# Attention block, windowed attention, batch norm and a recurrent layer

A Trainium2 kernel in raw Bass, and a series of changes to it. Each change is traced through the code, then its result is given.

Each of four batch entries passes through layer norm, four-head attention with a projection, a GELU layer pair and an eight-head attention over windows of 32 tokens; batch norm and a sigmoid recurrence in eight interleaved steps follow. The two halves of the 1024 tokens lie on partitions 0-63 and 64-127, so many tiles are 128 rows by 512 columns. PE writes its products to the PSUM tensors `T`, `O` and `R`; the scalar engine takes the exponentials and table functions, and the vector engine the sums, maxima and rounding. Windowed attention runs in `STAGES` = 4 rounds of two block pairs per batch entry: `blk_scores`, `blk_den`, `blk_pv` and `blk_out` fill `y1`, and `unify` then sums the heads into `x3`. The engines walk the same `timeline`, and named counting semaphores order the conflicting accesses across engines and the dependent steps on one engine.

## The inputs

The reference program's inputs, by name, type and shape:

~~~text
x: float32 [4, 64, 32, 32]
L0_conv_ln1_w: float32 [64]
L0_conv_ln1_b: float32 [64]
L0_conv_qkv_w: float32 [192, 64]
L0_conv_proj_w: float32 [64, 64]
L0_conv_proj_b: float32 [64]
L0_conv_ln2_w: float32 [64]
L0_conv_ln2_b: float32 [64]
L0_conv_fc1_w: float32 [128, 64]
L0_conv_fc1_b: float32 [128]
L0_conv_fc2_w: float32 [64, 128]
L0_conv_fc2_b: float32 [64]
L1_attn_Wq: float32 [512, 64]
L1_attn_Wk: float32 [512, 64]
L1_attn_Wv: float32 [512, 64]
L1_attn_Wu: float32 [64, 512]
L1_attn_bu: float32 [64]
L1_ffn_W: float32 [64, 64]
L1_ffn_V: float32 [64, 64]
L1_ffn_gamma: float32 [64]
L1_ffn_beta: float32 [64]
~~~

## The kernel

This version passes the check below. Parts that the changes do not touch are left out, as marked.

~~~python
from contextlib import ExitStack
import concourse.bass as bass
from concourse import mybir
F32 = mybir.dt.float32
BF16 = mybir.dt.bfloat16
I32 = mybir.dt.int32
ALU = mybir.AluOpType
ACT = mybir.ActivationFunctionType
AX_X = mybir.AxisListType.X
P = 128
B, C, N = 4, 64, 1024
HALF = N // 2
H0 = 4
HD = C // H0
HP = P // H0
KT = N // P
PARTS = 3
RUNS = (((0, 0), (1, 1)), ((0, 1), (0, 2)), ((1, 0), (2, 0)))
TERMS = sum(len(r) for r in RUNS)
KQ = TERMS * HD
PART_OF_ROW = tuple(sum((tuple(term[q] for term in r) for r in RUNS), ()) for q in range(2))
QT = KT // 2
ROWS = H0 * QT
PIECES = ROWS * 2
UNITS = KT * 2
H1 = 8
W = 32
TQ = 4
TG = HALF // TQ
NG = P // (H1 * TQ)
GU = TG // NG
GK = W + TQ
BLOCKS = HALF // W
BK = 2 * W
BQ = H1 * W
PAD = W - 1
XW = HALF + W
WX_PARTS = B + 1
STAGES = 4
TOKS = 2
PAIRS = BLOCKS // 2
PPS = PAIRS // STAGES
PPT = PAIRS // TOKS
UPS = GU // STAGES
UPB = UPS // 2
RC = HALF // STAGES
GSEL = 2
UPG = GU // GSEL
UQ = NG * TQ
M1_ROWS = GSEL * PARTS * UPG
MASKED = -1e30
L = 8
CH = HALF // L
RUNNERS = 2
BR = B // RUNNERS
COLS = BR * CH
FIRSTS = (6, 0, 0)
WARM = sum(L - first for first in FIRSTS[:-1])
ALL_PASSES = 2 * CH
START_TOL = 2.0 ** -18
GRAM_LIMIT = 4.0
VECTORS = ["ln1_w", "ln1_b", "proj_b", "ln2_w", "ln2_b", "fc1_b", "fc2_b", "attn_b", "gamma", "beta"]
FIRST = {"mean_c": P, "center": P, "vectors": len(VECTORS), "eye": C, "wq": P, "wk": P, "wv": P}
REST = {"ident": P, "mean_all": P, "shift_half": P, "den_select": P, "window_mask": UPB * 2 * GK + P,
        "block_ones": C, "unit_tokens": P, "part_scale": 4, "wproj": C, "wproj_c": P, "wfc1": 2 * P, "wfc2": C, "w_in": P, "v_rec": P}
EARLY = {"w1q": H1 * C, "w1k": H1 * C, "w1v": H1 * C, "w1u": H1 * C, "unit_select": UPG * P}
def layernorm_stages(b, which, i=0):
    return [(n, b, which, i) for n in ("ln_mean", "ln_square", "ln_var", "ln_scale")]
def project_stages(b):
    return [*layernorm_stages(b, 1), ("project", b), ("split", b), ("project_v", b)]
def max_stages(b, half, units, done=0):
    pieces = [("max_piece", b, half, i) for i in range(done, PIECES)]
    per = -(-len(pieces) // (units - 1))
    out = [pieces[i * per:(i + 1) * per] for i in range(units - 1)]
    return out + [[("max_neg", b, half), ("max_rows", b, half), ("max_parts", b, half)]]
def mlp_stages(b):
    return [("den", b), ("den_exp", b), ("o_norm", b, 0), ("o_norm", b, 1), ("proj", b), *layernorm_stages(b, 2), ("fc1", b), ("fc2", b)]
# ... lines 78 to 91 left out
UNIFY_CUT = 3
MAX_UNITS = 7
VALUES_AFTER = 4
MAX_EARLY = 4
FIRST_GAP = 3
COST = {"scores": 1.71, "values": 1.77, "max_piece": 0.62}
def unify_parts(b):
    return 2 if b == B - 1 else 1
def out_stages(b, i):
    return [*layernorm_stages(b, 4, i), ("wx", b, i)]
# ... lines 102 to 121 left out
def rest_stages(b):
    return [*mlp_stages(b), *layernorm_stages(b, 3), *window_stages(b), *out_stages(b, 0)]
# ... lines 124 to 139 left out
ROOM = {"ln_mean": 4.11, "ln_square": 1.1, "ln_var": 2.94, "ln_scale": 1.52, "den": 1.74, "den_exp": 0.55,
# ... lines 141 to 143 left out
LAST_CUT = 1
RELAY_AT = 3
# ... lines 146 to 170 left out
def build(nc, a, out):
    with ExitStack() as ctx:
        def sb(name, shape, dt=F32):
            return ctx.enter_context(nc.sbuf_tensor(name, shape, dt))
        def sem(name):
            return ctx.enter_context(nc.semaphore(name))
# ... lines 177 to 197 left out
        X = sb("X", [P, B, HALF])
# ... lines 199 to 212 left out
        QX = [x[0:KQ + PARTS, :, :, :] for x in QX_all]
        KX = [x[0:KQ + PARTS, :, :, :] for x in KX_all]
        VT = [sb(f"VT{i}", [P, KT, H0, HP]) for i in range(2)]
# ... lines 216 to 228 left out
        hid = o_norm
        x2s = [sb(f"x2_{i}", [P, HALF]) for i in range(2)]
        idle = [x[:, :, :, :].rearrange("p a h n -> p (a h n)").bitcast(F32) for x in (QX_all[B % 2], KX_all[B % 2])]
        last_rlog, last_rden = (idle[0][:, i * 2 * HALF:(i + 1) * 2 * HALF].rearrange("p (a n) -> p a n", a=2) for i in range(2))
        last_rstep = idle[1][:, 0:2 * HALF].rearrange("p (a n) -> p a n", a=2)
        last_ln = {n: idle[i // 2][:, i % 2 * HALF + (i // 2) * 2 * HALF:][:, 0:HALF]
                   for i, n in enumerate(("ln_d", "ln_q", "ln_l", "ln_r"))}
        xh = sb("xh", [P, HALF])
        xp = sb("xp", [P, XW])
        xn = xp[:, PAD:PAD + HALF]
        xbd16 = sb("xbd16", [P, 2, XW], BF16)
        z = sb("z", [P, BLOCKS, H1, W])
        z16 = zs[:, 0:TG * H1 * TQ // 2].bitcast(BF16).rearrange("p (t h q) -> p t h q", h=H1, q=TQ)
        y1 = zs[:, :].rearrange("p (h n) -> p h n", h=H1)
        x_tok = sb("x_tok", [P, PAIRS, P])
        sel = z[:, :, :, :].rearrange("p i h q -> p (i h q)").bitcast(BF16)[:, 0:2 * PARTS * TERMS * C]
        sel = sel.rearrange("p (q r t m) -> p q r t m", q=2, r=PARTS, t=TERMS)
        neg_m1 = sb("neg_m1", [P, GSEL, PARTS, 2 * UPG])
        m1_hi = sb("m1_hi", [PARTS * 2 * UPG, GSEL, P], BF16)
        m1_rest = sb("m1_rest", [PARTS * 2 * UPG, GSEL, P])
        m1_mid = sb("m1_mid", [PARTS * 2 * UPG, GSEL, P], BF16)
        m1_part = sb("m1_part", [M1_ROWS + UQ, GSEL, P], BF16)
        p1 = sb("p1", [P, 2, 2, PPS * BQ])
        x3 = sb("x3", [P, B, HALF])
        wx = sb("wx", [P, L, B, CH])
        ys = probs[:, 0, :, :].rearrange("p a n -> p (a n)").rearrange("p (s b c) -> p s b c", s=L, b=B)
# ... lines 255 to 260 left out
        T = ctx.enter_context(nc.psum_tensor("T", [P, 3, 512], F32))
        O = ctx.enter_context(nc.psum_tensor("O", [P, 512], F32))
        R = ctx.enter_context(nc.psum_tensor("R", [P, 4, 512], F32))
        scratch = nc.dram_tensor("qk_scratch", [B, 2, 2, PARTS, HD, H0, HALF], BF16, kind="Internal").ap()
        names = """x0_in first_in x_in rest_in early_in fills pool_fills unit_sel_done abd_mm gbd_mm abd_done
            ln_ctr ln_sq ln_var ln_log ln_rstd ln_norm
            bias_mm bias_done fold_mm fold_done qk_mm v_mm qk_hi qk_rst qk_mid qk_lo qk_dram qk_in v_copied
            max_mm max_red negmax negmax_t mx_h mx_r mx_m mx_done shift_in
            st_mm exp_done pv_mm o_copied den_mm den_log rden_done den_prod rden_new o_normed proj_mm x1_done
            fc1_mm gelu_done fc2_mm x2_done
            xp_pad xbd_cast z_mm z_copied z_cast tok_mm tok_copied
            sel_zero sel_done lay_mm lay_in lay_in2
            sw_mm sw_max m1_rep m1_t m1_h m1_r m1_m m1_done
            s1_mm p1_exp den1_mm den1_log rden1_done pv1_mm y1_done fin_mm x3_even x3_done
            wx_mm wx_copied bn_part bn_own bn_mm bn_mean bn_shift bn_sq bn_var bn_log bn_rstd bn_a bn_b bn_done
            gram_mm gram_sum gram_share ydiff_m pre_mm y_done ends_mm y0_moved y0_done ydiff_a ydiff_b
            dmax_t flag_a flag_b xpre_mm xy_done xends_mm xy0_done res_done xres_done out_done""".split()
        g = {n: sem(n) for n in names}
        def half_rows(h):
            return slice(h * C, (h + 1) * C)
        def qk_rows(q, half):
            return half_rows(q ^ half)
        def bias_bank(half):
            return (R[:, 3, :], O[:, :])[half]
        timeline = order_of_stages()
        lns = [a for name, *a in timeline if name == "ln_mean"]
        def ln_no(b, which, i=0):
            return lns.index([b, which, i])
        def ln_cols(b, which, i):
            r0, r1 = unify_rounds(b, i) if which == 4 else (0, STAGES)
            return slice(r0 * RC, r1 * RC)
        def ln_in(b, which, i):
            return {1: X[:, b, :], 2: x1[:, :], 3: x2s[b % 2][:, :], 4: x3[:, b, :]}[which][:, ln_cols(b, which, i)]
        def apart(b, which=2):
            return b == B - 1 and which in (2, 3)
        def ln_bufs(b, which, i=0):
            return {n: x[:, ln_cols(b, which, i)] for n, x in (last_ln if apart(b, which) else own_ln).items()}
# ... lines 298 to 307 left out
        def chunks(b, i):
            c = ln_cols(b, 4, i)
            return slice(c.start // L, c.stop // L)
        def wx_bank(b, i):
            return R[:, 2 if i + 1 < unify_parts(b) else 1, :][:, ln_cols(b, 4, i)]
        def ln_dst(b, which, i=0):
            if which < 3:
                return x_ln[:, :]
            if which == 3:
                return xn
            return ln_bufs(b, which, i)["ln_d"] if (b, which) == (B - 2, 4) else xh[:, ln_cols(b, which, i)]
        def pair(b):
            return T[:, 0:2, :] if apart(b) else R[:, 0:2, :]
        def single(b):
            return T[:, 2, :] if apart(b) else R[:, 0, :]
        LAID = 4 * H0 - 1
        QK_READS = sum(len(r) // len({term[q] for term in r}) for r in RUNS for q in range(2))
        def laid(h, n):
            return 4 * h + n
        def lay_bank(q, half):
            return (R[:, half, :] if q else (R[:, 2, :], O[:, :])[half])
        def v_bank(b):
            return R[:, 2 if b < 2 else 0, :]
        def recip_bufs(b):
            return (last_rlog, last_rden, last_rstep) if apart(b) else (rlog[:, :, :], rden[:, :, :], rstep[:, :, :])
        def unify_rounds(b, i):
            return (0, STAGES) if unify_parts(b) == 1 else ((0, UNIFY_CUT), (UNIFY_CUT, STAGES))[i]
        def ring_count(name, b, *rest):
            if name == "scores":
                return "exp_done", (b * UNITS + rest[0]) * H0 + rest[1] + 1
            if name == "max_piece":
                return "max_red", (2 * b + rest[0]) * PIECES + rest[1] + 1
            return "mx_r", 2 * b + rest[0] + 1
        banks = [T[:, 0, :], T[:, 1, :], T[:, 2, :], R[:, 3, :], R[:, 0, :], R[:, 1, :], R[:, 2, :]]
        OWN, LENT = (0, 1, 2), (3, 6)
        ring, ring_free, lent_free, norm_free = {}, {}, {}, []
        def plan_ring():
            shared, owner, turn = (*OWN, 3), {}, {}
            for at, (name, b, *rest) in enumerate((*a, None)[:max(2, len(a))] for a in timeline):
                item = (name, b, *rest)
                if item == ("project_v", 1):
                    shared = range(len(banks))
                    owner[4] = owner[5] = "qk_rst", 4
                    owner[6] = "v_copied", 2
                elif item == ("ln_mean", 2, 1, 0):
                    shared = (*OWN, *LENT)
                    norm_free.extend((owner[4], owner[5]))
                elif name == "blk_scores" and rest == [0]:
                    shared, lent_free[b] = OWN, [owner[i] for i in LENT]
                elif name == "blk_den" and rest == [STAGES - 1]:
                    shared = (*OWN, *LENT)
                    for i in LENT:
                        owner[i], turn[i] = ("p1_exp", STAGES * (b + 1)), at
                if name in ("scores", "max_piece", "max_rows"):
                    i = min(shared, key=lambda i: turn.get(i, -1))
                    ring[item], ring_free[item] = banks[i], owner.get(i)
                    owner[i], turn[i] = ring_count(*item), at
        plan_ring()
        def unify_bank(b, i, half):
            return R[:, (2 if i + 1 < unify_parts(b) else 0) + half, :]
        def s1_bank(b, r):
            return T[:, 0:2, :] if b == B - 1 and r % 2 else R[:, 2:4, :]
        def den1_bank(b, r):
            return R[:, 0:2, :]
        def pv1_bank(b, r):
            return [T[:, 2, :], O[:, :]] if b == B - 1 else [R[:, 0, :], R[:, 1, :]]
        def win_bank(b, r):
            return R[:, 2:4, :] if b == B - 1 and r % 2 == 0 else R[:, 0:2, :]
        def z_banks(b):
            return 4 if b == B - 1 else 2
        def rden1(b, r):
            return last_rden if b == B - 1 and r % 2 else rden[:, :, :]
        def rnn_bank(step, i):
            bank = (T[:, 0, :], T[:, 1, :], T[:, 2, :], R[:, 3, :])[2 * i + step % 2]
            return bank[:, 0:COLS].rearrange("p (b c) -> p b c", b=BR)
        own_ln = {"ln_d": ln_d[:, :], "ln_q": ln_q[:, :], "ln_l": ln_l[:, :], "ln_r": ln_r[:, :]}
        def run(stages):
            for name, *args in timeline:
                if name in stages:
                    stages[name](*args)
        block = ctx.enter_context(nc.Block())
        @block.sync
        def _(sp):
            def load_x(b0, b1, signal):
                for half in range(2):
                    sp.dma_start(X[half_rows(half), b0:b1, :],
                                 a["x"][b0:b1, :, half * HALF:(half + 1) * HALF].rearrange("b c n -> c b n")).then_inc(g[signal], 16)
            load_x(0, 1, "x0_in")
            sp.dma_start(pack["first"][:], a["first"]).then_inc(g["first_in"], 16)
            sp.dma_start(pack["early"], a["early"]).then_inc(g["early_in"], 16)
            sp.dma_start(pack["rest"][:], a["rest"]).then_inc(g["rest_in"], 16)
# ... lines 399 to 421 left out
            def shift_rows(b, half):
                sp.wait_ge(g["mx_done"], 2 * b + half + 1)
                for p in range(PARTS):
                    sp.dma_start(QX[b % 2][KQ + p:KQ + p + 1, half, :, :].rearrange("o h (t n) -> o (h t) n", n=P),
                                 mx_part[p * ROWS:(p + 1) * ROWS, :]).then_inc(g["shift_in"], 16)
            run({"split": relayout, "max_parts": shift_rows})
            def store():
                for half in range(2):
                    sp.dma_start(out[:, :, half * HALF:(half + 1) * HALF].rearrange("b c n -> c b n"),
                                 res[half_rows(half), :, :]).then_inc(g["out_done"], 16)
            sp.wait_ge(g["res_done"], 1)
            store()
# ... lines 434 to 456 left out
        def _(pe):
            mm = nc.tensor.matmul
            def keep_clock(n, src=zeros16, bank=T[:, 2, :]):
                for _ in range(n):
                    mm(bank, src[:, 0:P], src[:, 0:512], start=True, stop=True)
            def ln_mean(b, which, i):
                if which == 1 and b >= 3:
                    pe.wait_ge(g["wx_copied"], b - 2)
                elif which == 1 and b:
                    pe.wait_ge(g["qk_rst"], 2 * b)
                    pe.wait_ge(g["x_in"], 32)
                    if b == 1:
                        pe.wait_ge(g["lay_in"], LAID)
                        pe.wait_ge(g["fold_done"], 3)
                    elif b == 2:
                        for free in norm_free:
# ... lines 473 to 588 left out
            def proj(b):
                for half in range(2):
                    pe.wait_ge(g["o_normed"], 2 * b + half + 1)
                    last = mm(single(b)[half_rows(half), :], t["wproj"], o_norm[:, half, :], start=True, stop=True)
                last.then_inc(g["proj_mm"], 1)
            def fc1(b):
                pe.wait_ge(g["ln_norm"], ln_no(b, 2) + 1)
                for half in range(2):
                    last = mm(pair(b)[:, half, :], t["wfc1"][half_rows(half), half, :], x_ln[half_rows(half), :], start=True, stop=True)
                last.then_inc(g["fc1_mm"], 1)
            def fc2(b):
                pe.wait_ge(g["gelu_done"], b + 1)
                for half in range(2):
                    last = mm(single(b)[half_rows(half), :], t["wfc2"], hid[:, half, :], start=True, stop=True)
                last.then_inc(g["fc2_mm"], 1)
            def keys(b):
                if b == B - 1:
                    keep_clock(3, ones16)
# ... lines 607 to 610 left out
                        pe.wait_ge(g["wx_copied"], b)
                if h >= z_banks(b):
                    pe.wait_ge(g["z_copied"], b * H1 + h - z_banks(b) + 1)
                mm(R[:, h % z_banks(b), :], abd[:, h, :], xn, start=True, stop=True).then_inc(g["z_mm"], 1)
            def tokens(b, r):
                pe.wait_ge(g["z_copied"], b * H1 + H1 - z_banks(b) + 1 + r)
                if r == 0:
                    pe.wait_ge(g["xp_pad"], b + 1)
                for k in range(PPT):
                    i = r * PPT + k
                    for odd in range(2):
                        last = mm(R[half_rows(odd), r, k * P:(k + 1) * P], xp[:, (2 * i + odd) * W:(2 * i + odd) * W + BK], t["ident"],
                                  start=True, stop=True)
                last.then_inc(g["tok_mm"], 1)
            def windows(b, r):
                if r == 0:
                    pe.wait_ge(g["xbd_cast"], b + 1)
                    pe.wait_ge(g["z_cast"], H1 * (b + 1))
                if b < B - 1:
                    pe.wait_ge(*((g["sw_max"], b * STAGES + r) if r else (g["tok_copied"], (b + 1) * TOKS)))
                elif r == 1:
                    pe.wait_ge(g["tok_copied"], (b + 1) * TOKS)
                elif r:
                    pe.wait_ge(g["sw_max"], b * STAGES + r - 1)
                for k in range(2):
                    bank = win_bank(b, r)[:, k, :]
                    mm(bank[:, 0:UPB * 2 * GK], win_mask[:, UPB * 2 * GK:], win_mask[:, 0:UPB * 2 * GK], start=True, stop=False)
                    for i in range(UPB):
                        for gi in range(NG):
                            tg = ((r * 2 + k) * UPB + i) * NG + gi
                            last = mm(bank[gi * 32:(gi + 1) * 32, i * 2 * GK:(i + 1) * 2 * GK], z16[:, tg, :, :],
                                      xbd16[:, :, tg * TQ:tg * TQ + GK], start=False, stop=(i == UPB - 1))
                last.then_inc(g["sw_mm"], 1)
# ... lines 644 to 651 left out
            def blk_scores(b, r):
# ... lines 653 to 664 left out
                for half in range(2):
                    for k in range(PPS):
                        i = r * PPS + k
                        by_head = s1[:, half, k * BQ:(k + 1) * BQ].rearrange("p (h q) -> p h q", h=H1)
                        for uu in range(2):
                            mm(by_head[:, :, uu * UQ:(uu + 1) * UQ], unit_sel[:, (i % 4) * 4 + uu * 2 + half, :], m1_part[:, i // 4, :],
                               start=(k == 0 and uu == 0), stop=False)
                for k in range(PPS):
                    for odd in range(2):
                        i = 2 * (r * PPS + k) + odd
                        for half in range(2):
                            last = mm(s1[half_rows(odd), half, k * BQ:(k + 1) * BQ], xp[half_rows(half), i * W:i * W + BK],
                                      z[half_rows(half), i, :, :], start=False, stop=(k + 1 == PPS))
                last.then_inc(g["s1_mm"], 1)
            def blk_den(b, r):
                n = b * STAGES + r
                pe.wait_ge(g["p1_exp"], n + 1)
                if b == B - 1 and r:
                    pe.wait_ge(g["den1_log"], n)
                elif r:
                    pe.wait_ge(g["y1_done"], n)
                for half in range(2):
                    for odd in range(2):
                        last = mm(den1_bank(b, r)[half_rows(half), odd, :], t["block_ones"][half_rows(odd), :], p1[half_rows(odd), r % 2, half, :],
                                  start=True, stop=True)
                last.then_inc(g["den1_mm"], 1)
            def blk_pv(b, r):
# ... lines 692 to 694 left out
                elif r:
                    pe.wait_ge(g["y1_done"], n)
                for k in range(PPS):
                    for half in range(2):
                        for odd in range(2):
                            last = mm(pv1_bank(b, r)[odd][half_rows(half), k * BQ:(k + 1) * BQ],
                                      x_tok[half_rows(odd), r * PPS + k, half_rows(half)],
                                      p1[half_rows(odd), r % 2, half, k * BQ:(k + 1) * BQ], start=True, stop=True)
                last.then_inc(g["pv1_mm"], 1)
            def unify(b, h0, i):
                r0, r1 = unify_rounds(b, i)
                if h0 == 0:
                    pe.wait_ge(g["y1_done"], b * STAGES + r1)
                for odd in range(2):
                    for half in range(2):
                        last = mm(unify_bank(b, i, half)[half_rows(odd ^ half), r0 * RC:r1 * RC], gbd[half_rows(half), h0 + odd, half_rows(half)],
                                  y1[half_rows(half), h0 + odd, r0 * RC:r1 * RC], start=(h0 == 0), stop=(h0 + 2 == H1))
                if h0 + 2 == H1:
                    last.then_inc(g["fin_mm"], 1)
            def wx_(b, i):
                if i == 1:
                    keep_clock(7, ones16)
                pe.wait_ge(g["ln_norm"], ln_no(b, 4, i) + 1)
                mm(wx_bank(b, i), t["w_in"], ln_dst(b, 4, i), start=True, stop=True).then_inc(g["wx_mm"], 1)
            def products():
# ... lines 720 to 725 left out
                for h in range(H1):
                    for half in range(2):
                        last = mm(R[half_rows(half), 2, h * C:(h + 1) * C],
                                  t["w1q"][:, h, :], t["w1k"][:, h, :], start=True, stop=True)
                last.then_inc(g["abd_mm"], 1)
                for h in range(H1):
                    for half in range(2):
                        last = mm(O[half_rows(half), h * C:(h + 1) * C],
                                  t["w1v"][:, h, :], t["w1u"][:, h, :], start=True, stop=True)
                last.then_inc(g["gbd_mm"], 1)
                pe.wait_ge(g["fold_done"], 2)
                mm(R[:, 1, 2:3], t["wproj_c"], v_bias[:], start=True, stop=True).then_inc(g["fold_mm"], 1)
            pe.wait_ge(g["fills"], 1)
            keep_clock(7)
            pe.wait_ge(g["x0_in"], 32)
            pe.wait_ge(g["first_in"], 16)
            run({"products": products, "ln_mean": ln_mean, "ln_var": ln_var, "project": project, "project_v": project_v,
                 "relay": relay, "max_piece": max_piece, "max_rows": max_rows, "scores": scores, "values": values, "den": den, "proj": proj, "fc1": fc1, "fc2": fc2, "keys": keys,
                 "queries": queries, "tokens": tokens, "windows": windows, "win_rows": win_rows, "blk_scores": blk_scores,
                 "blk_den": blk_den, "blk_pv": blk_pv, "unify": unify, "wx": wx_})
# ... lines 746 to 752 left out
            pe.wait_ge(g["bn_done"], 1)
            def rnn_step(step, first, i, done, at):
                n = at + (step - first) * RUNNERS + i
                bank = rnn_bank(step, i)
# ... lines 757 to 762 left out
            for ps, first in enumerate(FIRSTS):
# ... lines 764 to 767 left out
                for step in range(first, L):
                    for i in range(RUNNERS):
                        rnn_step(step, first, i, g["y_done"], at).then_inc(g["pre_mm"], 1)
                at += (L - first) * RUNNERS
                pe.wait_ge(g["y_done"], at)
                mm(R[:, 0, 0:B], t["shift_half"], ys[:, L - 1, :, CH - 1], start=True, stop=True).then_inc(g["ends_mm"], 1)
            pe.wait_ge(g["ydiff_b"], 1)
            mm(R[0:1, 1, 0:P], stat[:, 12:13], t["ident"], start=True, stop=True).then_inc(g["dmax_t"], 1)
            pe.wait_ge(g["flag_b"], 1)
            moved = pe.value_load(flag[0:1, 0:1])
# ... lines 778 to 786 left out
        def _(act):
            A = nc.scalar.activation
            def ln_square(b, which, i):
                act.wait_ge(g["ln_ctr"], ln_no(b, which, i) + 1)
                A(ln_bufs(b, which, i)["ln_q"], ln_bank(b, which, i, 0), ACT.Square).then_inc(g["ln_sq"], 1)
            def ln_var(b, which, i):
                buf = ln_bufs(b, which, i)
                act.wait_ge(g["ln_var"], ln_no(b, which, i) + 1)
                A(buf["ln_l"], ln_bank(b, which, i, 1), ACT.Ln, bias=eps[:, 0:1]).then_inc(g["ln_log"], 1)
                act.wait_ge(g["ln_log"], ln_no(b, which, i) + 1)
                A(buf["ln_r"], buf["ln_l"], ACT.Exp, scale=-0.5).then_inc(g["ln_rstd"], 1)
# ... lines 798 to 815 left out
            def relay(b, h):
                for n, (q, half) in enumerate(((1, 0), (1, 1), (0, 0), (0, 1))):
                    if h or n != 1:
                        act.wait_ge(g["lay_mm"], 4 * h + n + 1)
                        A((QX, KX)[q][0][0:KQ, half, h, :], lay_bank(q, half)[0:KQ, :], ACT.Copy).then_inc(g["lay_in"], 1)
# ... lines 821 to 826 left out
            def den(b):
                act.wait_ge(g["den_mm"], b + 1)
                A(recip_bufs(b)[0], pair(b), ACT.Ln).then_inc(g["den_log"], 1)
            def den_exp(b):
                act.wait_ge(g["den_log"], b + 1)
                A(recip_bufs(b)[1], recip_bufs(b)[0], ACT.Exp, scale=-1.0).then_inc(g["rden_done"], 1)
            def fc1(b):
                act.wait_ge(g["fc1_mm"], b + 1)
                A(hid[:, :, :], pair(b), ACT.Gelu, bias=fc1_bias[:, 0:1]).then_inc(g["gelu_done"], 1)
                nc.scalar.preload_act_table_set("natural_log_exp_and_others")
            def queries(b, h):
                act.wait_ge(g["z_mm"], b * H1 + h + 1)
                A(z[:, :, h, :], R[:, h % z_banks(b), :].rearrange("p (i q) -> p i q", q=W), ACT.Copy).then_inc(g["z_copied"], 1)
# ... lines 840 to 855 left out
            def wx_(b, i):
                act.wait_ge(g["wx_mm"], b + 1 + i)
                A(wx[:, :, b, chunks(b, i)], wx_bank(b, i).rearrange("p (c s) -> p s c", s=L), ACT.Copy).then_inc(g["wx_copied"], 1)
            def products():
                act.wait_ge(g["fold_mm"], 1)
                A(v_bias[:], R[:, 1, 0:1], ACT.Copy).then_inc(g["fold_done"], 1)
                A(fc1_bias[:], R[:, 1, 1:2], ACT.Identity, bias=v["fc1_b"]).then_inc(g["fold_done"], 1)
                act.wait_ge(g["abd_mm"], 1)
                act.wait_ge(g["fills"], 2)
# ... lines 865 to 873 left out
                act.wait_ge(g["fold_mm"], 2)
                A(proj_bias[:], R[:, 1, 2:3], ACT.Identity, bias=v["proj_b"]).then_inc(g["fold_done"], 1)
            act.wait_ge(g["pool_fills"], 5)
            nc.scalar.preload_act_table_set("natural_log_exp_and_others")
# ... lines 878 to 890 left out
            def states(step, i):
                return A(ys[:, step, i * BR:(i + 1) * BR, :], rnn_bank(step, i), ACT.Sigmoid)
# ... lines 893 to 905 left out
        def _(dve):
            TT, TS, STT = nc.vector.tensor_tensor, nc.vector.tensor_scalar, nc.vector.scalar_tensor_tensor
            def masks():
                dve.wait_ge(g["early_in"], 16)
                dve.wait_ge(g["rest_in"], 16)
                nc.vector.tensor_copy(win_mask[:], t["window_mask"][0:TQ, :])
                for gs in range(GSEL):
                    nc.vector.tensor_copy(m1_part[M1_ROWS:M1_ROWS + UQ, gs, :], t["unit_tokens"][M1_ROWS:M1_ROWS + UQ, :])
                nc.vector.tensor_copy(unit_sel[:], t["unit_select"]).then_inc(g["unit_sel_done"], 1)
            def ln_scale(b, which, i):
                buf = ln_bufs(b, which, i)
# ... lines 917 to 925 left out
            def project(b):
# ... lines 927 to 933 left out
                for half in range(2):
                    dve.wait_ge(g["qk_hi"], 2 * b + half + 1)
                    STT(qk_rest[:, half, :], R[:, half, :], qk_bias[:, half:half + 1], hi_rows[:, half, :], ALU.add, ALU.subtract).then_inc(g["qk_rst"], 1)
            def split(b):
                for half in range(2):
# ... lines 939 to 944 left out
            def relay(b, h):
                if h == 0:
                    dve.wait_ge(g["lay_mm"], 2)
                    nc.vector.tensor_copy(KX[0][0:KQ, 1, 0, :], lay_bank(1, 1)[0:KQ, :]).then_inc(g["lay_in2"], 1)
            def max_piece(b, half, i):
                row, kh = divmod(i, 2)
                n = (2 * b + half) * PIECES + i
                dve.wait_ge(g["max_mm"], n + 1)
                nc.vector.tensor_reduce(part_max[:, row, kh:kh + 1], ring["max_piece", b, half, i], AX_X, ALU.max).then_inc(g["max_red"], 1)
            def max_neg(b, half):
                dve.wait_ge(g["max_red"], (2 * b + half + 1) * PIECES)
                for p in range(PARTS):
                    last = nc.vector.tensor_reduce(neg_max[:, p, :], part_max[:, :, :], AX_X, ALU.max, negate=True)
                last.then_inc(g["negmax"], 1)
            def max_rows(b, half):
                hn = 2 * b + half
                dve.wait_ge(g["negmax_t"], hn + 1)
                rows = ring["max_rows", b, half][0:PARTS * ROWS, 0:P]
                nc.vector.tensor_copy(mx_hi[:], rows).then_inc(g["mx_h"], 1)
                dve.wait_ge(g["mx_h"], hn + 1)
                STT(mx_rest[:], mx_hi[:], t["part_scale"][0:PARTS * ROWS, 2:3], rows, ALU.mult, ALU.add).then_inc(g["mx_r"], 1)
            def max_parts(b, half):
                hn = 2 * b + half
# ... lines 968 to 970 left out
                if hn:
                    dve.wait_ge(g["shift_in"], 16 * PARTS * hn)
                STT(mx_part[:], mx_mid[:], t["part_scale"][0:PARTS * ROWS, 3:4], mx_rest[:], ALU.mult, ALU.add).then_inc(g["mx_done"], 1)
            def values(b, u):
                half, j = divmod(u, KT)
# ... lines 976 to 981 left out
            def o_norm_(b, half):
# ... lines 983 to 985 left out
                _, first, step = (x[:, half, :] for x in recip_bufs(b))
                TT(step, pair(b)[:, half, :], first, ALU.mult).then_inc(g["den_prod"], 1)
                dve.wait_ge(g["den_prod"], n)
                STT(step, step, 2.0, first, ALU.subtract, ALU.mult, reverse0=True).then_inc(g["rden_new"], 1)
                dve.wait_ge(g["rden_new"], n)
                TT(o_norm[:, half, :], o_sb[:, half, :], step, ALU.mult).then_inc(g["o_normed"], 1)
            def proj(b):
                dve.wait_ge(g["proj_mm"], b + 1)
                if b == 0:
                    dve.wait_ge(g["fold_done"], 3)
                STT(x1[:], single(b), proj_bias[:], X[:, b, :], ALU.add, ALU.add).then_inc(g["x1_done"], 1)
            def fc2(b):
                dve.wait_ge(g["fc2_mm"], b + 1)
                STT(x2s[b % 2][:], single(b), v["fc2_b"], x1[:], ALU.add, ALU.add).then_inc(g["x2_done"], 1)
            def keys(b):
                dve.wait_ge(g["ln_norm"], ln_no(b, 3) + 1)
                nc.vector.tensor_copy(xp[C:P, 0:PAD], xp[0:C, HALF:HALF + PAD]).then_inc(g["xp_pad"], 1)
            def round_keys(b):
                dve.wait_ge(g["xp_pad"], b + 1)
                for half in range(2):
                    last = nc.vector.tensor_copy(xbd16[half_rows(half), half, :], xp[half_rows(half), :])
                last.then_inc(g["xbd_cast"], 1)
# ... lines 1008 to 1013 left out
            def tokens(b, r):
                dve.wait_ge(g["tok_mm"], b * TOKS + r + 1)
                nc.vector.tensor_copy(x_tok[:, r * PPT:(r + 1) * PPT, :],
                                      R[:, r, :].rearrange("p (k m) -> p k m", m=P)).then_inc(g["tok_copied"], 1)
# ... lines 1018 to 1028 left out
            def win_rows(b):
# ... lines 1030 to 1032 left out
                dve.wait_ge(g["m1_h"], b + 1)
                STT(m1_rest[:], m1_hi[:], t["part_scale"][rows1, 0:1], ps, ALU.mult, ALU.add).then_inc(g["m1_r"], 1)
            def win_parts(b):
                dve.wait_ge(g["m1_r"], b + 1)
                nc.vector.tensor_copy(m1_mid[:], m1_rest[:]).then_inc(g["m1_m"], 1)
                dve.wait_ge(g["m1_m"], b + 1)
                STT(m1_part[rows1, :, :], m1_mid[:], t["part_scale"][rows1, 1:2], m1_rest[:], ALU.mult, ALU.add).then_inc(g["m1_done"], 1)
            def blk_out(b, r):
                n = b * STAGES + r
                dve.wait_ge(g["rden1_done"], n + 1)
                dve.wait_ge(g["pv1_mm"], n + 1)
                for odd in range(2):
                    cols = y1[:, :, r * RC:(r + 1) * RC].rearrange("p h (k a q) -> p k a h q", k=PPS, a=2)[:, :, odd]
                    last = TT(cols, pv1_bank(b, r)[odd].rearrange("p (k h q) -> p k h q", k=PPS, h=H1),
                              rden1(b, r)[:, odd, :].rearrange("p (k h q) -> p k h q", k=PPS, h=H1), ALU.mult)
                last.then_inc(g["y1_done"], 1)
            def wx_part(b, i):
                dve.wait_ge(g["wx_copied"], b + 1 + i)
                nc.vector.bn_stats(bn_parts[:, b + i, :], wx[:, :, b, chunks(b, i)]).then_inc(g["bn_part"], 1)
            def unify(b, h0, i):
                if h0 + 2 < H1:
                    return
                r0, r1 = unify_rounds(b, i)
                dve.wait_ge(g["fin_mm"], b + 1 + i)
                cols = slice(r0 * RC, r1 * RC)
                for half in range(2):
                    rows = half_rows(half)
                    STT(x3[rows, b, cols], unify_bank(b, i, half)[rows, cols], v["attn_b"][rows, :], x2s[b % 2][rows, cols],
                        ALU.add, ALU.add).then_inc(g["x3_even"], 1)
                for half in range(2):
                    rows = half_rows(half)
                    dve.wait_ge(g["x3_even"], 2 * (b + i) + half + 1)
                    last = TT(x3[rows, b, cols], x3[rows, b, cols], unify_bank(b, i, half)[half_rows(1 - half), cols], ALU.add)
                last.then_inc(g["x3_done"], 1)
            nc.vector.memset(abd[:], 0.0).then_inc(g["fills"], 1)
            nc.vector.memset(gbd[:], 0.0).then_inc(g["fills"], 1)
            dve.wait_ge(g["x0_in"], 32)
            dve.wait_ge(g["first_in"], 16)
            run({"masks": masks, "relay": relay, "ln_scale": ln_scale, "project": project, "split": split,
                 "o_norm": o_norm_, "round": round_keys, "wx": wx_part, "max_piece": max_piece, "max_neg": max_neg,
                 "max_rows": max_rows, "max_parts": max_parts, "values": values, "proj": proj, "fc2": fc2, "keys": keys,
                 "round_query": round_query, "tokens": tokens, "win_max": win_max, "win_rows": win_rows, "win_parts": win_parts,
# ... lines 1075 to 1077 left out
            dve.wait_ge(g["bn_mm"], 1)
            TT(stat[:, 3:4], R[:, 0, 0:1], stat[:, 0:1], ALU.subtract).then_inc(g["bn_shift"], 1)
            TS(stat[:, 5:6], R[:, 0, 0:1], -1.0, None, ALU.mult).then_inc(g["bn_mean"], 1)
            dve.wait_ge(g["bn_shift"], 1)
            TT(stat[:, 4:5], stat[:, 3:4], stat[:, 3:4], ALU.mult).then_inc(g["bn_sq"], 1)
            dve.wait_ge(g["bn_sq"], 1)
            TT(stat[:, 6:7], R[:, 0, 1:2], stat[:, 4:5], ALU.add).then_inc(g["bn_var"], 1)
            dve.wait_ge(g["bn_rstd"], 1)
            TT(stat[:, 9:10], stat[:, 8:9], v["gamma"], ALU.mult).then_inc(g["bn_a"], 1)
            dve.wait_ge(g["bn_a"], 1)
            STT(stat[:, 10:11], stat[:, 5:6], stat[:, 9:10], v["beta"], ALU.mult, ALU.add).then_inc(g["bn_b"], 1)
            dve.wait_ge(g["bn_b"], 1)
            for steps in (wx[:, FIRSTS[0]:, :, :], wx[:, 0:FIRSTS[0], :, :]):
                flat = steps.rearrange("p s b c -> p (s b c)")
                TS(flat, flat, stat[:, 9:10], stat[:, 10:11], ALU.mult, ALU.add).then_inc(g["bn_done"], 1)
            def result(step):
                return TT(res[:].rearrange("p b (c s) -> p b c s", s=L)[:, :, :, step], ys[:, step],
                          x3[:].rearrange("p b (c s) -> p b c s", s=L)[:, :, :, step], ALU.add)
            def new_starts(dst, last_sem):
                nc.vector.tensor_copy(dst[:, :, 1:CH], ys[:, L - 1, :, 0:CH - 1])
                nc.vector.tensor_copy(dst[:, :, 0], R[:, 0, 0:B]).then_inc(last_sem, 1)
            dve.wait_ge(g["gram_mm"], 1)
            nc.vector.tensor_reduce(stat[:, 11:12], R[:, 2, 0:P], AX_X, ALU.add, apply_absolute_value=True).then_inc(g["gram_sum"], 1)
            dve.wait_ge(g["gram_sum"], 1)
            TS(stat[:, 14:15], stat[:, 11:12], 1.0 / GRAM_LIMIT, None, ALU.mult).then_inc(g["gram_share"], 1)
            for ps in range(1, len(FIRSTS)):
                dve.wait_ge(g["ends_mm"], ps)
# ... lines 1105 to 1111 left out
            dve.wait_ge(g["y0_moved"], 1)
            TT(ydiff[:], y0n[:], y0[:], ALU.subtract).then_inc(g["ydiff_a"], 1)
            dve.wait_ge(g["ydiff_a"], 1)
            nc.vector.tensor_reduce(stat[:, 15:16], ydiff[:].rearrange("p b c -> p (b c)"), AX_X, ALU.max,
                                    apply_absolute_value=True).then_inc(g["ydiff_m"], 1)
            dve.wait_ge(g["ydiff_m"], 1)
            STT(stat[:, 12:13], stat[:, 15:16], 1.0 / START_TOL, stat[:, 14:15], ALU.mult, ALU.max).then_inc(g["ydiff_b"], 1)
            dve.wait_ge(g["dmax_t"], 1)
            nc.vector.tensor_reduce(stat[0:1, 13:14], R[0:1, 1, 0:P], AX_X, ALU.max).then_inc(g["flag_a"], 1)
# ... lines 1121 to 1133 left out
def kernel(**inputs):
# ... lines 1135 to 1139 left out
    def both(m):
        o = np.zeros((2 * m.shape[0], 2 * m.shape[1]), m.dtype)
        o[:m.shape[0], :m.shape[1]] = m
        o[m.shape[0]:, m.shape[1]:] = m
        return o
    def twice(x):
        return np.concatenate([x, x])
    pp = np.arange(P)
    arr = {"ident": np.eye(P, dtype=f)}
    arr["eye"] = np.tile(np.eye(C, dtype=f), (2, 1))
    arr["mean_c"] = both(np.full((C, C), 1.0 / C, f))
    arr["center"] = np.eye(P, dtype=f) - arr["mean_c"]
    arr["mean_all"] = (pp[:, None] % C == pp[None] % C).astype(f) / f(2)
    arr["shift_half"] = (pp[:, None] + C == pp[None]).astype(f)
    arr["den_select"] = (pp[:, None] == pp[None] // HP * HP + HD).astype(f)
    k = np.arange(GK)
    arr["window_mask"] = np.zeros((TQ, UPB * 2 * GK + P), f)
    for q in range(TQ):
        arr["window_mask"][q, :UPB * 2 * GK] = np.tile(np.where((k >= q) & (k - q < W), 0.0, MASKED), UPB * 2)
        arr["window_mask"][q, UPB * 2 * GK:] = pp % TQ == q
    arr["unit_tokens"] = np.zeros((M1_ROWS + UQ, P), f)
    arr["unit_tokens"][M1_ROWS:] = pp[None] % UQ == np.arange(UQ)[:, None]
    arr["unit_select"] = np.zeros((M1_ROWS + UQ, UPG, P), f)
    row = np.arange(M1_ROWS) % (2 * UPG)
    odd, key = pp // BK, pp % BK
    for pair in range(UPG // 4):
        for uu in range(2):
            for half in range(2):
                e = pair * 4 + uu * 2 + half
                arr["unit_select"][:M1_ROWS, e] = (row[:, None] % 2 == half) & (row[:, None] // 2 == pair * 4 + 2 * odd[None] + uu)
                q = uu * UQ + np.arange(UQ)[:, None]
                arr["unit_select"][M1_ROWS:, e] = np.where((key[None] >= q) & (key[None] - q < W), 0.0, MASKED)
    arr["block_ones"] = np.ones((P, C), f)
    arr["part_scale"] = np.stack([-(pp >= r).astype(f) for r in (2 * UPG, 4 * UPG, ROWS, 2 * ROWS)], 1)
    arr["x"] = np.ascontiguousarray(g["x"].reshape(B, C, N))
    wqkv = g["L0_conv_qkv_w"]
    turned = [wqkv[i * C:(i + 1) * C].reshape(H0, HD, C).transpose(1, 0, 2).reshape(C, C) for i in range(2)]
    arr["wq"], arr["wk"], arr["wv"] = both(turned[0].T), both(turned[1].T), both(wqkv[2 * C:].T)
    wp = np.zeros((P, C), f)
    for h in range(H0):
        wp[h * HP:h * HP + HD] = g["L0_conv_proj_w"].T[h * HD:(h + 1) * HD]
    arr["wproj"] = wp
    arr["wproj_c"] = both(g["L0_conv_proj_w"].T)
    w1 = np.zeros((P, 2, P), f)
    for half in range(2):
        w1[half * C:(half + 1) * C, half] = g["L0_conv_fc1_w"].T
    arr["wfc1"] = w1
    arr["wfc2"] = np.ascontiguousarray(g["L0_conv_fc2_w"].T)
    def padded(m):
        return np.concatenate([m, np.zeros_like(m)])
# ... lines 1190 to 1206 left out
    for n in arrays:
        aps[n] = nc.dram_tensor(n, arrays[n].shape, mybir.dt.from_np(arrays[n].dtype), kind="ExternalInput").ap()
    out = nc.dram_tensor("result", (B, C, N), F32, kind="ExternalOutput").ap()
# ... lines 1210 to 1213 left out
~~~

## The check

Each version is built for the chip and then run in the instruction-level simulator with its race detector on. The run must end, and the outputs must be finite and agree with the reference within bounds. A version can fail by a data race (a PSUM bank conflict among them), a semaphore race, a deadlock, NaN or inf, wrong values, a read of memory that it has not written, or a refusal by the build. The simulator fills memory that was never written with NaN and refuses most reads of bytes that still belong to an earlier tile.

## Change 1, to the kernel above

~~~diff
--- before.py
+++ after.py
@@ -707,7 +707,7 @@
                     pe.wait_ge(g["y1_done"], b * STAGES + r1)
                 for odd in range(2):
                     for half in range(2):
-                        last = mm(unify_bank(b, i, half)[half_rows(odd ^ half), r0 * RC:r1 * RC], gbd[half_rows(half), h0 + odd, half_rows(half)],
+                        last = mm(unify_bank(b, i, odd)[half_rows(odd ^ half), r0 * RC:r1 * RC], gbd[half_rows(half), h0 + odd, half_rows(half)],
                                   y1[half_rows(half), h0 + odd, r0 * RC:r1 * RC], start=(h0 == 0), stop=(h0 + 2 == H1))
                 if h0 + 2 == H1:
                     last.then_inc(g["fin_mm"], 1)
@@ -1055,14 +1055,11 @@
                 r0, r1 = unify_rounds(b, i)
                 dve.wait_ge(g["fin_mm"], b + 1 + i)
                 cols = slice(r0 * RC, r1 * RC)
+                STT(x3[:, b, cols], unify_bank(b, i, 0)[:, cols], v["attn_b"], x2s[b % 2][:, cols], ALU.add, ALU.add).then_inc(g["x3_even"], 1)
+                dve.wait_ge(g["x3_even"], b + i + 1)
                 for half in range(2):
                     rows = half_rows(half)
-                    STT(x3[rows, b, cols], unify_bank(b, i, half)[rows, cols], v["attn_b"][rows, :], x2s[b % 2][rows, cols],
-                        ALU.add, ALU.add).then_inc(g["x3_even"], 1)
-                for half in range(2):
-                    rows = half_rows(half)
-                    dve.wait_ge(g["x3_even"], 2 * (b + i) + half + 1)
-                    last = TT(x3[rows, b, cols], x3[rows, b, cols], unify_bank(b, i, half)[half_rows(1 - half), cols], ALU.add)
+                    last = TT(x3[rows, b, cols], x3[rows, b, cols], unify_bank(b, i, 1)[half_rows(1 - half), cols], ALU.add)
                 last.then_inc(g["x3_done"], 1)
             nc.vector.memset(abd[:], 0.0).then_inc(g["fills"], 1)
             nc.vector.memset(gbd[:], 0.0).then_inc(g["fills"], 1)
~~~

The change selects the output bank in PE `unify` by `odd` instead of `half`, and has the vector engine add bank 0 with one full-height `STT` before two half-height `TT` adds from bank 1. Two things are to be checked: whether each bank and row range read into `x3` holds the matching half's head sums, and whether the `x3_even` wait at `b + i + 1` covers the `STT`.

For each head pair PE `unify` writes `unify_bank(b, i, odd)[half_rows(odd ^ half), r0 * RC:r1 * RC]`. With `odd` 0, bank 0 takes the even heads: half 0 in rows 0-63, half 1 in rows 64-127. With `odd` 1, bank 1 takes the odd heads: half 0 in rows 64-127, half 1 in rows 0-63. These are four distinct ranges of two whole quadrants each. The Trainium skill, page "PSUM — Partial Sum Buffer", confines a starting matmul's clearing to its bank and written quadrants, so no sum is lost.

The `STT` reads bank 0 row for row with `x3`. The `TT` for a half reads `half_rows(1 - half)` of bank 1, where that half's odd heads lie. Each half gets its own two sums.

The `STT` raises `x3_even` once per call. Calls are (0,0), (1,0), (2,0), (3,0) and (3,1), since `unify_parts` is 2 only for b = 3; `b + i + 1` numbers them 1 to 5. Both `TT` start after the `STT` has completed, and they write disjoint rows.

Verdict: it passes the check.

Result: the version passed the check.

## Change 2, to the kernel above

~~~diff
--- before.py
+++ after.py
@@ -707,7 +707,7 @@
                     pe.wait_ge(g["y1_done"], b * STAGES + r1)
                 for odd in range(2):
                     for half in range(2):
-                        last = mm(unify_bank(b, i, half)[half_rows(odd ^ half), r0 * RC:r1 * RC], gbd[half_rows(half), h0 + odd, half_rows(half)],
+                        last = mm(unify_bank(b, i, odd)[half_rows(odd ^ half), r0 * RC:r1 * RC], gbd[half_rows(half), h0 + odd, half_rows(half)],
                                   y1[half_rows(half), h0 + odd, r0 * RC:r1 * RC], start=(h0 == 0), stop=(h0 + 2 == H1))
                 if h0 + 2 == H1:
                     last.then_inc(g["fin_mm"], 1)
~~~

The change selects the output bank of the PE `unify` matmuls by `odd` instead of `half`, and leaves the vector engine's `unify` as it was. Two things are to be checked: whether each `start=True` matmul spares the sums already open in its bank and rows, and whether the `STT` and `TT` reads of `unify_bank(b, i, half)` find the sums belonging to the rows of `x3` they write.

The four (odd, half) matmuls of a head pair write to `unify_bank(b, i, odd)[half_rows(odd ^ half), ...]`: (0,0) to bank 0 rows 0-63, (0,1) to bank 0 rows 64-127, (1,0) to bank 1 rows 64-127, (1,1) to bank 1 rows 0-63. Each range is two whole quadrants and none repeats, so `start=(h0 == 0)` clears no open sum. The four sums come out whole; call them E0, E1, O0 and O1 for even or odd heads and the half.

The vector engine indexes the bank by `half`. For half 0 its `STT` reads bank 0 rows 0-63, which is E0, and its `TT` reads bank 0 rows 64-127, which is E1. For half 1 the `STT` reads bank 1 rows 64-127, which is O0, and the `TT` bank 1 rows 0-63, which is O1.

Rows 0-63 of `x3` thus hold E0 + E1 where E0 + O0 belongs, and rows 64-127 hold O0 + O1 where E1 + O1 belongs. The halves are different token ranges, so finite but wrong sums reach the output.

Verdict: it gives wrong values.

Result: the version gave wrong values.

~~~text
output 0 (4, 64, 32, 32): relative error 3.430e-01 (under 2e-2 is asked for); farthest at (3, 30, 2, 31): 6.25422477722168 for 3.078263521194458
~~~

## Change 3, on top of change 1

~~~diff
--- before.py
+++ after.py
@@ -278,6 +278,8 @@
         g = {n: sem(n) for n in names}
         def half_rows(h):
             return slice(h * C, (h + 1) * C)
+        def block_of(pair, odd):
+            return pair // 2 * 4 + pair % 2 + 2 * odd
         def qk_rows(q, half):
             return half_rows(q ^ half)
         def bias_bank(half):
@@ -617,10 +619,8 @@
                 if r == 0:
                     pe.wait_ge(g["xp_pad"], b + 1)
                 for k in range(PPT):
-                    i = r * PPT + k
-                    for odd in range(2):
-                        last = mm(R[half_rows(odd), r, k * P:(k + 1) * P], xp[:, (2 * i + odd) * W:(2 * i + odd) * W + BK], t["ident"],
-                                  start=True, stop=True)
+                    first = block_of(r * PPT + k, 0) * W
+                    last = nc.tensor.transpose(R[:, r, k * P:(k + 1) * P], xp[:, first:first + P], t["ident"])
                 last.then_inc(g["tok_mm"], 1)
             def windows(b, r):
                 if r == 0:
@@ -671,7 +671,7 @@
                                start=(k == 0 and uu == 0), stop=False)
                 for k in range(PPS):
                     for odd in range(2):
-                        i = 2 * (r * PPS + k) + odd
+                        i = block_of(r * PPS + k, odd)
                         for half in range(2):
                             last = mm(s1[half_rows(odd), half, k * BQ:(k + 1) * BQ], xp[half_rows(half), i * W:i * W + BK],
                                       z[half_rows(half), i, :, :], start=False, stop=(k + 1 == PPS))
@@ -1042,7 +1042,7 @@
                 dve.wait_ge(g["rden1_done"], n + 1)
                 dve.wait_ge(g["pv1_mm"], n + 1)
                 for odd in range(2):
-                    cols = y1[:, :, r * RC:(r + 1) * RC].rearrange("p h (k a q) -> p k a h q", k=PPS, a=2)[:, :, odd]
+                    cols = y1[:, :, r * RC:(r + 1) * RC].rearrange("p h (a k q) -> p k a h q", k=PPS, a=2)[:, :, odd]
                     last = TT(cols, pv1_bank(b, r)[odd].rearrange("p (k h q) -> p k h q", k=PPS, h=H1),
                               rden1(b, r)[:, odd, :].rearrange("p (k h q) -> p k h q", k=PPS, h=H1), ALU.mult)
                 last.then_inc(g["y1_done"], 1)
@@ -1163,7 +1163,7 @@
         for uu in range(2):
             for half in range(2):
                 e = pair * 4 + uu * 2 + half
-                arr["unit_select"][:M1_ROWS, e] = (row[:, None] % 2 == half) & (row[:, None] // 2 == pair * 4 + 2 * odd[None] + uu)
+                arr["unit_select"][:M1_ROWS, e] = (row[:, None] % 2 == half) & (row[:, None] // 2 == pair // 2 * 8 + pair % 2 * 2 + 4 * odd[None] + uu)
                 q = uu * UQ + np.arange(UQ)[:, None]
                 arr["unit_select"][M1_ROWS:, e] = np.where((key[None] >= q) & (key[None] - q < W), 0.0, MASKED)
     arr["block_ones"] = np.ones((P, C), f)
~~~

The change pairs blocks two apart through `block_of`, fills each pair's tokens with one 128-column transpose, and adapts `blk_scores`, `blk_out` and `unit_select`. Two things are to be checked: whether each transposed slice of `xp` stays in bounds and puts both blocks' keys in the right halves of `x_tok`, and whether `unit_select`, `blk_scores` and the `y1` columns in `blk_out` name the same block.

`block_of` gives pairs 0 to 7 the blocks (0,2), (1,3), (4,6), (5,7), (8,10), (9,11), (12,14), (13,15). The slice starts at `block_of(r * PPT + k, 0) * W`, at most 13 * 32 = 416, and ends at 544, which is `XW`. Block i uses keys i * 32 to i * 32 + 63, so slice columns 0-63 are the first block's keys and columns 64-127 those of the block two later. The transpose puts them on partitions 0-63 and 64-127, the `half_rows(odd)` that `blk_pv` reads from `x_tok`.

In `blk_scores`, `i = block_of(r * PPS + k, odd)` equals 4r + k + 2 * odd. The `(a k q)` split in `blk_out` puts that result at offset 64 * odd + 32 * k of round r, the same block.

`unit_select` picks unit `pair // 2 * 8 + pair % 2 * 2 + 4 * odd[None] + uu`, which is 2 * `block_of(pair, odd)` + uu. It peaks at 15 of `UPG` = 16, and four pairs cover one group's eight blocks, so `i % 4` and `i // 4` select that block's maxima.

Verdict: it passes the check.

Result: the version passed the check.

## Change 4, to the kernel above

This one passes the check and is taken as given; a later change starts from it.

~~~diff
--- before.py
+++ after.py
@@ -363,8 +363,8 @@
                     ring[item], ring_free[item] = banks[i], owner.get(i)
                     owner[i], turn[i] = ring_count(*item), at
         plan_ring()
-        def unify_bank(b, i, half):
-            return R[:, (2 if i + 1 < unify_parts(b) else 0) + half, :]
+        def unify_bank(b, i, odd):
+            return R[:, (2 if i + 1 < unify_parts(b) else 0) + odd, :]
         def s1_bank(b, r):
             return T[:, 0:2, :] if b == B - 1 and r % 2 else R[:, 2:4, :]
         def den1_bank(b, r):
~~~

## Change 5, on top of change 4

~~~diff
--- before.py
+++ after.py
@@ -1042,7 +1042,7 @@
                 dve.wait_ge(g["rden1_done"], n + 1)
                 dve.wait_ge(g["pv1_mm"], n + 1)
                 for odd in range(2):
-                    cols = y1[:, :, r * RC:(r + 1) * RC].rearrange("p h (k a q) -> p k a h q", k=PPS, a=2)[:, :, odd]
+                    cols = y1[:, :, r * RC:(r + 1) * RC].rearrange("p h (a k q) -> p k a h q", k=PPS, a=2)[:, :, odd]
                     last = TT(cols, pv1_bank(b, r)[odd].rearrange("p (k h q) -> p k h q", k=PPS, h=H1),
                               rden1(b, r)[:, odd, :].rearrange("p (k h q) -> p k h q", k=PPS, h=H1), ALU.mult)
                 last.then_inc(g["y1_done"], 1)
~~~

The change splits the `y1` columns in `blk_out` as `(a k q)` instead of `(k a q)`, so `odd` becomes the outer index. Two things are to be checked: whether each column range of `y1` receives the result of the block that `blk_scores` computed for that `k` and `odd`, and whether the output view and the `pv1_bank` and `rden1` views have matching shapes.

In `blk_scores` the block is `i = 2 * (r * PPS + k) + odd`, which is 4r + 2k + odd with `PPS` = 2. `blk_pv` keeps that identity: pair `r * PPS + k` of `x_tok`, and `pv1_bank(b, r)[odd]` at columns `k * BQ`. Block 4r + 2k + odd owns the 32 columns of `y1` that start 64 * k + 32 * odd into round r. The new split `(a k q)` with `a` = `odd` addresses 64 * odd + 32 * k.

The two agree for (k, odd) = (0, 0) and (1, 1). For (0, 1), the result of block 4r + 1 lands at offset 64, the place of block 4r + 2. For (1, 0), the result of block 4r + 2 lands at offset 32, the place of block 4r + 1.

The slice still has shape p, k = 2, h = 8, q = 32, as both `(k h q)` views have, so the build accepts it. All 128 columns are written, but in every round the middle two blocks are exchanged. `unify` sums `y1` in column order and adds `x2s` at the same columns, so those tokens receive another block's attention.

Verdict: it gives wrong values.

Result: the version gave wrong values.

~~~text
output 0 (4, 64, 32, 32): relative error 8.610e-02 (under 2e-2 is asked for); farthest at (3, 30, 2, 31): 4.6507248878479 for 3.078263521194458
~~~

## Change 6, to the kernel above

~~~diff
--- before.py
+++ after.py
@@ -733,7 +733,7 @@
                         last = mm(O[half_rows(half), h * C:(h + 1) * C],
                                   t["w1v"][:, h, :], t["w1u"][:, h, :], start=True, stop=True)
                 last.then_inc(g["gbd_mm"], 1)
-                pe.wait_ge(g["fold_done"], 2)
+                pe.wait_ge(g["fold_done"], 1)
                 mm(R[:, 1, 2:3], t["wproj_c"], v_bias[:], start=True, stop=True).then_inc(g["fold_mm"], 1)
             pe.wait_ge(g["fills"], 1)
             keep_clock(7)
~~~

The change lowers the PE wait on `fold_done` in `products` from 2 to 1 before the matmul that writes `R[:, 1, 2:3]`. Two things are to be checked: whether `v_bias` is complete when `fold_done` reaches 1, and whether the scalar engine's read of `R[:, 1, 1:2]` for `fc1_bias` is ordered against that matmul's write to the same bank.

In `products` the scalar engine issues `A(v_bias[:], R[:, 1, 0:1], ACT.Copy)` and then `A(fc1_bias[:], R[:, 1, 1:2], ACT.Identity, bias=v["fc1_b"])`, each raising `fold_done` by one. Its queue is strict FIFO and an attached increment fires on completion, so at `fold_done` = 1 `v_bias` is written. The matmul's operand is ready.

The second activation reads column 1 of `R[:, 1, :]`, and the matmul writes column 2 of the same bank, both on all 128 partitions. Its completion is the increment to 2. The scalar engine's next line waits on `abd_mm`, and from `abd_mm` to the matmul the PE lines contain no wait but this one, so no later scalar signal can order the two.

The first activation completes, `fold_done` reaches 1, PE passes the wait and starts writing, and the `fc1_bias` read may still be in progress. By the Trainium skill, page "PSUM — Partial Sum Buffer", two engines in one bank and quadrant collide even at disjoint columns, reads included, and hardware does not arbitrate. This is a data race on that bank.

Verdict: it fails with a data race.

Result: the version failed with a data race.

~~~text
PsumBankConflict: PSUM bank conflict (core 0): PE WRITE(R) and the earlier Activation READ(R) both use PSUM bank 5, partitions 0-31, and nothing orders them: the earlier instruction is Activation instruction #36 and engine PE is only synchronized with Activation instructions through #35. Two engines may not access one 2048-byte PSUM bank within the same 32-partition quadrant at the same time, reads included and whether or not their bytes overlap (here partitions 0-127 on Activation and 0-127 on PE): the bank is one single-ported RAM per partition and the hardware does not arbitrate. On trn2 the NEFF runs to completion and NRT reports TRAINIUM_NC_ERROR_TYPE_PSUM_COLLISION (NRT_EXEC_COMPLETED_WITH_ERR, code 1004), a colliding read can return corrupted data and a colliding Activation or DVE write is mostly dropped; measured for every pairing of a PE write, an Activation read or write and a DVE read or write in one block, clean across quadrants and across banks. Order the two with a semaphore wait, or put them on different banks. (neuron-cc's scheduler fences such pairs, in a pass concourse does not run; Tile serializes the accesses to each PSUM bank.)
[cut]
~~~
